# A change to a kernel

A Trainium2 kernel in raw Bass. Each change is traced through the code before it is run; then its result is given, and at the end why.

## The inputs

From the reference program:

~~~python
kernel_name = 'mk_xattn_ffn_d2_seqx_r4_91e8bc'
~~~

The reference program's inputs, by name, type and shape:

~~~text
x: float32 [4, 512, 512]
ctx_1024: float32 [4, 512, 256]
L0_xattn_in_proj_w: float32 [512, 256]
L0_xattn_conv_w: float32 [512, 1, 4]
L0_xattn_conv_b: float32 [512]
L0_xattn_x_proj_w: float32 [48, 512]
L0_xattn_dt_proj_w: float32 [512, 16]
L0_xattn_dt_proj_b: float32 [512]
L0_xattn_A_log: float32 [512, 16]
L0_xattn_D: float32 [512]
L0_ffn_Wr: float32 [512, 32]
L0_ffn_Wg: float32 [32, 512, 352]
L0_ffn_Wu: float32 [32, 512, 352]
L0_ffn_Wd: float32 [32, 352, 512]
L0_ffn_Wsg: float32 [512, 1408]
L0_ffn_Wsu: float32 [512, 1408]
L0_ffn_Wsd: float32 [1408, 512]
L0_ffn_Wse: float32 [512, 1]
L1_xattn_Wq: float32 [512, 512]
L1_xattn_bq: float32 [512]
L1_xattn_Wk: float32 [256, 512]
L1_xattn_bk: float32 [512]
L1_xattn_Wv: float32 [256, 512]
L1_xattn_bv: float32 [512]
L1_xattn_Wkv_dca: float32 [256, 1024]
L1_xattn_bkv_dca: float32 [1024]
L1_xattn_qn_w: float32 [32]
L1_xattn_qn_b: float32 [32]
L1_xattn_kn_w: float32 [32]
L1_xattn_kn_b: float32 [32]
L1_xattn_kn_dca_w: float32 [32]
L1_xattn_kn_dca_b: float32 [32]
L1_xattn_Wo: float32 [512, 512]
L1_xattn_bo: float32 [512]
L1_ffn_router_w: float32 [512, 32]
L1_ffn_router_bias: float32 [32]
L1_ffn_w_gate: float32 [32, 512, 256]
L1_ffn_w_up: float32 [32, 512, 256]
L1_ffn_w_down: float32 [32, 256, 512]
L1_ffn_sw_gate: float32 [512, 512]
L1_ffn_sw_up: float32 [512, 512]
L1_ffn_sw_down: float32 [512, 512]
~~~

## The kernel

This version passes the check below. Parts that the changes do not touch are left out, as marked.

~~~python
from contextlib import ExitStack
import numpy as np
import concourse.bass as bass
from concourse import mybir
F32 = mybir.dt.float32
BF16 = mybir.dt.bfloat16
I32 = mybir.dt.int32
ALU = mybir.AluOpType
ACT = mybir.ActivationFunctionType
AX_X = mybir.AxisListType.X
P = 128
B, S, H = 4, 512, 512
T = B * S
NT = T // P
TB = S // P
# ... lines 16 to 54 left out
    def sb(self, name, shape, dt=F32):
        return self.ctx.enter_context(self.nc.sbuf_tensor(name, shape, dt))
# ... lines 57 to 93 left out
            pool.iota(idx_i[:, :], [[CAP, E]], base=1, channel_multiplier=0).then_inc(filled, 1)
            pool.iota(tile_i[:, :], [[1, 2]], base=0, channel_multiplier=2).then_inc(filled, 1)
            pool.wait_ge(filled, 7)
            pool.affine_select(out=c["ident"][:, :], in_=c["ident"][:, :], compare_op=ALU.not_equal, fill=1.0,
                               base=0, pattern=[[-1, P]], channel_multiplier=1).then_inc(made, 1)
            pool.affine_select(out=tri_all[:, :], in_=tri_all[:, :], compare_op=ALU.is_gt, fill=0.0,
                               base=0, pattern=[[1, P]], channel_multiplier=-1).then_inc(made, 1)
        @block.vector
        def _(dve):
            dve.wait_ge(made, 2)
            dve.wait_ge(filled, 7)
            dve.tensor_copy(c["before_bf"][:, :], tri_all[:, :]).then_inc(cast, 1)
            dve.tensor_copy(c["slot0"][:, :], idx_i[:, :]).then_inc(cast, 1)
            dve.tensor_copy(c["tile_no"][:, :], tile_i[:, :]).then_inc(cast, 1)
def mamba_stage(nc, pl0, c, I, D, x):
    with ExitStack() as ctx:
        pl = Pools(nc, ctx)
        ctx.callback(pl.clear)
        RING = 4
        HB = TB // 2
        N_IT = B * NST
        w_in = pl.sb("w_in", [P, KC, H])
        w_xp = pl.sb("w_xp", [P, KH, XD])
        w_dt = pl.sb("w_dt", [RK, H])
        conv_w = pl.sb("conv_w", [P, TB, CONV])
        conv_b = pl.sb("conv_b", [P, TB])
        dt_b = pl.sb("dt_b", [P, TB])
        a_log = pl.sb("a_log", [P, NST, TB])
        a_neg = pl.sb("a_neg", [P, NST, TB])
        d_col = pl.sb("d_col", [P, TB])
        d_diag = pl.sb("d_diag", [P, TB, P])
        one = pl.sb("one", [P, 1])
# ... lines 126 to 131 stand in the diff
        dt = pl.sb("dt", [P, 2, TB, S])
        du = pl.sb("du", [P, 2, TB, S])
        e1 = pl.sb("e1", [P, TB, S])
        w1 = pl.sb("w1", [P, TB, S])
        gate = pl.sb("gate", [P, TB, S])
        dA = pl.sb("dA", [P, 2, TB, S])
        hs = pl.sb("hs", [P, 2, TB, S])
        hc = pl.sb("hc", [P, 2, TB, S])
        bcst = pl.sb("bcst", [P, RING, 2, S])
        st = pl.sb("st", [P, NT, 6])
        mv = pl.sb("mv", [P, NT, 2])
        ve = pl.sb("ve", [P, NT])
        rs = pl.sb("rs", [P, NT])
        nb = pl.sb("nb", [P, NT])
        ps_y = pl.ps("ps_y", [P, TB, S])
        ps_b = pl.ps("ps_b", [P, HB, S])
        ps_w = pl.ps("ps_w", [P, 2, S])
        sem = {n: pl.sem0("m_" + n) for n in (
# ... lines 150 to 156 stand in the diff
        half = lambda h: slice(h * HB, (h + 1) * HB)
        FILLS = (T + P) // P + 1 + n_zero
        def convolved(b, t):
            return t + 1 if b == 0 else TB * b - HB + t + 1
        with nc.Block() as block:
            @block.sync
            def _(sp):
                def context(b):
                    sp.dma_start(ctxT[:, :, :], I["ctxT"][:, b * S:(b + 1) * S].rearrange("(k p) n -> p k n", p=P))\
                      .then_inc(sem["ctxin"], 16)
                def spread(it):
                    b, n, q = it // NST, it % NST, it % RING
                    if it >= RING:
                        sp.wait_ge(sem["dBu"], 2 * (it - RING + 1))
                        sp.wait_ge(sem["hc"], 2 * (it - RING + 1))
                    for w in range(2):
                        r = b * 2 * NST + w * NST + n
                        sp.dma_start(bcst[:, q, w, :], D["bc"][r:r + 1, :].to_broadcast([P, S])).then_inc(bcin[q], 16)
                def rows_out(b):
                    sp.wait_ge(sem["xdc"], b + 1)
                    sp.dma_start(D["bc"][b * 2 * NST:(b + 1) * 2 * NST, :], xd[RK:XD, :]).then_inc(sem["bcout"], 16)
                    sp.wait_ge(sem["bcout"], 16 * (b + 1))
                sp.dma_start(w_in[:, :, :], I["in_projT"].rearrange("(k p) n -> p k n", p=P)).then_inc(sem["win"], 16)
                context(0)
                for dst, src in ((conv_w[:, :, :], I["conv_w"].rearrange("(t p) j -> p t j", p=P)),
                                 (conv_b[:, :], I["conv_b"]), (dt_b[:, :], I["dt_b"]),
                                 (d_col[:, :], I["d_col"]),
                                 (w_xp[:, :, :], I["x_projT"].rearrange("(k p) n -> p k n", p=P)),
                                 (w_dt[:, :], I["dt_projT"]),
                                 (a_log[:, :, :], I["a_log"].rearrange("p (n t) -> p n t", t=TB))):
                    sp.dma_start(dst, src).then_inc(sem["weights"], 16)
                sp.dma_start(x[:, :, :], I["x"].rearrange("(t p) h -> p t h", p=P)).then_inc(sem["xin"], 16)
# ... lines 189 to 201 left out
            def _(pool):
                def fill(i):
                    wide = bc(c["zeros"][:, :], 1, H // P)
                    if i <= (T + P) // P:
                        r = T + i * P
                        pool.dma_start(D["x0"][r:r + P, :].rearrange("p (c z) -> p c z", z=P), wide).then_inc(sem["zfill"], 16)
                    else:
                        r = (i - (T + P) // P - 1) * P
                        pool.dma_start(D["xs0"][r:r + P, 0:H].rearrange("p (c z) -> p c z", z=P), wide).then_inc(sem["zfill"], 16)
                        pool.dma_start(D["xs0"][r:r + P, H:], c["zeros"][:, 0:XW - H]).then_inc(sem["zfill"], 16)
                pool.wait_ge(sem["ve"], 1)
                pool.tensor_tensor(rs[:, :], ve[:, :], c["minus_half"][:, 0:NT], ALU.pow).then_inc(sem["rs"], 1)
                for it in range(N_IT):
# ... lines 215 to 218 left out
                    for h in range(2):
# ... lines 220 to 224 left out
                        pool.tensor_tensor(hc[:, it % 2, half(h), :], hs[:, it % 2, half(h), :],
                                           bc(bcst[:, q, 1, :], 1, HB), ALU.mult).then_inc(sem["hc"], 1)
                pool.wait_ge(sem["zfill"], 16 * (FILLS + n_zero))
            @block.scalar
            def _(act):
                def padded(b, ts):
                    for t in ts:
                        act.wait_ge(sem["inproj"], TB * b + t + 1)
                        if b == 1:
                            act.wait_ge(sem["tapped"], HB)
                        if b > 0:
                            act.wait_ge(sem["conv"], convolved(b - 1, t if b > 1 else HB - 1))
                        act.activation(xpad[:, t, CONV - 1:], ps_w[:, t % 2, :], ACT.Copy).then_inc(sem["xpadc"], 1)
                def inner(b, ts):
                    for t in ts:
                        if b == 0 and t >= HB:
                            act.wait_ge(sem["tapped"], t - HB + 1)
                            src = e1[:, t, :]
                        else:
                            act.wait_ge(sem["conv"], convolved(b, t))
                            src = ps_w[:, t % 2, :]
# ... lines 246 to 248 left out
                        act.activation(u[:, t, :], src, ACT.Silu, bias=conv_b[:, t:t + 1])\
                           .then_inc(sem["u"], 1)
                def gates(b):
                    act.wait_ge(sem["nb"], 1)
                    act.wait_ge(sem["rs"], 1)
                    if b > 0:
                        act.wait_ge(sem["tr"], TB * b)
                    for t in range(TB):
                        j = b * TB + t
                        act.activation(gate[:, t, :], x[:, j, :], ACT.Silu, scale=rs[:, j:j + 1],
                                       bias=nb[:, j:j + 1]).then_inc(sem["gate"], 1)
                def rows(b):
# ... lines 261 to 263 left out
                    act.activation(xd[:, :], ps_w[0:XD, 0, :], ACT.Copy).then_inc(sem["xdc"], 1)
                def steps(b, ts):
                    for t in ts:
                        act.wait_ge(sem["dtmm"], TB * b + t + 1)
                        if b > 0:
                            act.wait_ge(sem["soft"], TB)
                        if b > 1:
                            act.wait_ge(sem["dtsum"], TB * (b - 1))
                        act.activation(e1[:, t, :], ps_w[:, t % 2, :], ACT.Abs, bias=dt_b[:, t:t + 1])\
                           .then_inc(sem["abs"], 1)
                        act.activation(dt[:, b % 2, t, :], ps_w[:, t % 2, :], ACT.Relu, bias=dt_b[:, t:t + 1])\
                           .then_inc(sem["relu"], 1)
                def powers(b):
                    for t in range(TB):
                        act.wait_ge(sem["abs"], TB * b + t + 1)
                        act.activation(e1[:, t, :], e1[:, t, :], ACT.Exp, scale=-1.0).then_inc(sem["exp"], 1)
                def past_one(b):
                    for t in range(TB):
                        act.wait_ge(sem["exp"], TB * b + t + 1)
                        act.activation(w1[:, t, :], e1[:, t, :], ACT.Identity, bias=one[:, 0:1]).then_inc(sem["onep"], 1)
                def summed(b, ts):
                    for t in ts:
                        act.wait_ge(sem["dtsum"], TB * (b - 1) + t + 1)
                        act.activation(dt[:, b % 2, t, :], ps_w[:, t % 2, :], ACT.Copy).then_inc(sem["dt"], 1)
                def added(b, ts):
                    for t in ts:
                        act.wait_ge(sem["tr"], TB * b + t + 1)
                        act.activation(x[:, b * TB + t, :], ps_w[:, t % 2, :], ACT.Copy).then_inc(sem["xadd"], 1)
                def logs(b):
                    for t in range(TB):
                        act.wait_ge(sem["corr"], TB * b + t + 1)
                        act.activation(w1[:, t, :], w1[:, t, :], ACT.Ln).then_inc(sem["ln"], 1)
                act.wait_ge(sem["weights"], 16 * 7)
                act.activation(a_neg[:, :, :], a_log[:, :, :], ACT.Exp).then_inc(sem["aexp"], 1)
# ... lines 298 to 306 stand in the diff
                for it in range(N_IT):
                    b, n = it // NST, it % NST
                    if b > 0:
                        if n == 3:
                            added(b - 1, (0, 1))
                        if n == 4:
                            added(b - 1, (2, 3))
                    if b < B - 1:
                        if n == 6:
                            padded(b + 1, (0, 1))
                        if n == 7:
                            padded(b + 1, (2, 3))
                        if n == 8:
                            inner(b + 1, (0, 1))
                        if n == 9:
                            inner(b + 1, (2, 3))
                    if n == 10:
                        gates(b)
                    if b < B - 1:
                        if n == 10:
                            rows(b + 1)
                        if n == 11:
                            steps(b + 1, (0, 1))
                        if n == 12:
                            steps(b + 1, (2, 3))
                            powers(b + 1)
                            past_one(b + 1)
                        if n == 14:
                            logs(b + 1)
                        if n == 15:
                            summed(b + 1, range(TB))
                    for h in range(2):
                        if n == 0:
                            act.wait_ge(sem["dt"], TB * b + (h + 1) * HB)
                        if it >= 2:
                            act.wait_ge(sem["scan"], 2 * (it - 2) + h + 1)
                        for t in range(h * HB, (h + 1) * HB):
                            i = act.activation(dA[:, it % 2, t, 1:], dt[:, b % 2, t, 1:], ACT.Exp, scale=a_neg[:, n, t:t + 1])
                        i.then_inc(sem["dA"], 1)
            @block.vector
            def _(dve):
                dve.memset(xpad[:, :, 0:CONV - 1], 0.0).then_inc(sem["pad"], 1)
                dve.memset(dA[:, :, :, 0:1], 0.0).then_inc(sem["diag"], 1)
                dve.memset(one[:, :], 1.0).then_inc(sem["pad"], 1)
                dve.wait_ge(sem["weights"], 16 * 7)
                for t in range(TB):
                    for j in range(CONV):
                        dve.tensor_scalar(c_diag[:, t, j, :], c["ident"][:, :], conv_w[:, t, j:j + 1], None, ALU.mult)\
                           .then_inc(sem["diag"], 1)
                for t in range(TB):
                    dve.tensor_scalar(d_diag[:, t, :], c["ident"][:, :], d_col[:, t:t + 1], None, ALU.mult)\
                       .then_inc(sem["diag"], 1)
                dve.tensor_scalar(minus[:, :], c["ident"][:, :], -1.0, None, ALU.mult).then_inc(sem["diag"], 1)
                dve.wait_ge(sem["aexp"], 1)
                dve.tensor_scalar(a_neg[:, :, :], a_neg[:, :, :], -1.0, None, ALU.mult).then_inc(sem["aneg"], 1)
                def taps():
                    for t in range(HB, TB):
                        dve.wait_ge(sem["xpadc"], t + 1)
                        dve.tensor_scalar(e1[:, t, :], xpad[:, t, 0:S], conv_w[:, t, 0:1], None, ALU.mult).then_inc(sem["tap"], 1)
                        for j in range(1, CONV):
                            dve.wait_ge(sem["tap"], (t - HB) * (CONV - 1) + j)
# ... lines 368 to 377 stand in the diff
                    dve.wait_ge(sem["stats"], 2 * NT)
                    dve.tensor_scalar(ve[:, :], mv[:, :, 1], LN_EPS, None, ALU.add).then_inc(sem["ve"], 1)
                def offsets():
                    dve.wait_ge(sem["rs"], 1)
                    dve.scalar_tensor_tensor(out=nb[:, :], in0=mv[:, :, 0], scalar=-1.0, in1=rs[:, :],
                                             op0=ALU.mult, op1=ALU.mult).then_inc(sem["nb"], 1)
                def corrections(b, ts=range(TB)):
                    for t in ts if b == 0 else ():
                        dve.wait_ge(sem["exp"], TB * b + t + 1)
                        dve.tensor_scalar(w1[:, t, :], e1[:, t, :], 1.0, None, ALU.add).then_inc(sem["onep"], 1)
                    for t in ts:
                        dve.wait_ge(sem["onep"], TB * b + t + 1)
                        dve.scalar_tensor_tensor(out=e1[:, t, :], in0=w1[:, t, :], scalar=-1.0, in1=e1[:, t, :],
                                                 op0=ALU.add, op1=ALU.subtract).then_inc(sem["corr"], 1)
                def softened(ts):
                    for t in ts:
                        dve.wait_ge(sem["ln"], t + 1)
                        dve.tensor_tensor(e1[:, t, :], w1[:, t, :], e1[:, t, :], ALU.subtract).then_inc(sem["soft"], 1)
                def steps(b, ts=range(TB)):
                    for t in ts if b == 0 else ():
                        dve.wait_ge(sem["soft"], TB * b + t + 1)
                        dve.wait_ge(sem["relu"], TB * b + t + 1)
                        dve.tensor_tensor(dt[:, b % 2, t, :], dt[:, b % 2, t, :], e1[:, t, :], ALU.add)\
                           .then_inc(sem["dt"], 1)
                    for t in ts:
                        dve.wait_ge(sem["dt"], TB * b + t + 1)
                        dve.wait_ge(sem["u"], TB * b + t + 1)
                        dve.tensor_tensor(du[:, b % 2, t, :], dt[:, b % 2, t, :], u[:, t, :], ALU.mult)\
                           .then_inc(sem["du"], 1)
                def gated(b):
                    for t in range(TB):
                        dve.wait_ge(sem["gate"], TB * b + t + 1)
                        dve.wait_ge(sem["sum"], 2 * (NST * (b + 1) - 1) + t // HB + 1)
                        dve.tensor_tensor(gate[:, t, :], ps_y[:, t, :], gate[:, t, :], ALU.mult).then_inc(sem["yz"], 1)
                def added(b, ts):
                    for t in ts:
                        dve.wait_ge(sem["tr"], TB * b + t + 1)
                        xt = x[:, b * TB + t, :]
                        dve.tensor_tensor(xt, ps_w[:, t % 2, :], xt, ALU.add).then_inc(sem["xadd"], 1)
                def core(it, halves=range(2)):
                    b, n, q = it // NST, it % NST, it % RING
                    dve.wait_ge(bcin[q], 32 * (it // RING + 1))
                    for h in halves:
                        if it > 0 or h > 0:
                            dve.wait_ge(sem["scan"], 2 * it + h)
                        dve.tensor_tensor(ps_b[:, :, :], du[:, b % 2, half(h), :], bc(bcst[:, q, 0, :], 1, HB), ALU.mult)\
                           .then_inc(sem["dBu"], 1)
                        dve.wait_ge(sem["dBu"], 2 * it + h + 1)
                        dve.wait_ge(sem["dA"], 2 * it + h + 1)
                        if it >= 2:
                            dve.wait_ge(sem["hc"], 2 * (it - 2) + h + 1)
                        dve.tensor_tensor_scan(hs[:, it % 2, half(h), :].rearrange(flat),
                                               dA[:, it % 2, half(h), :].rearrange(flat),
# ... lines 431 to 447 stand in the diff
                        if n == 1:
                            gated(b - 1)
                    if b < B - 1:
                        if n == 13:
                            corrections(b + 1)
                        if n == 15:
                            steps(b + 1)
                    core(it)
                gated(B - 1)
                added(B - 1, range(TB))
            @block.tensor
            def _(pe):
                def project(b, ts):
                    pe.wait_ge(sem["ctxin"], 16 * (b + 1))
                    for t in ts:
                        if b == 0:
                            if t >= 2:
                                pe.wait_ge(sem["xpadc"], t - 1)
                        else:
                            pe.wait_ge(sem["xadd"], TB * (b - 1))
                            if t >= 2:
                                pe.wait_ge(sem["xpadc"], TB * b + t - 1)
                            else:
                                pe.wait_ge(sem["dt"], TB * b)
                        for k in range(KC):
                            i = pe.matmul(ps_w[:, t % 2, :], w_in[:, k, t * P:(t + 1) * P], ctxT[:, k, :],
                                          start=k == 0, stop=k == KC - 1)
                        i.then_inc(sem["inproj"], 1)
                def convolve(b, ts):
                    for t in ts:
                        pe.wait_ge(sem["xpadc"], TB * b + min(t + 3, TB))
                        if t >= 2:
                            pe.wait_ge(sem["u"], TB * b + t - 1)
                        for j in range(CONV):
                            i = pe.matmul(ps_w[:, t % 2, :], c_diag[:, t, j, :], xpad[:, t, j:j + S],
                                          start=j == 0, stop=j == CONV - 1)
                        i.then_inc(sem["conv"], 1)
                def rows(b):
                    pe.wait_ge(sem["u"], TB * (b + 1))
                    for k in range(KH):
                        i = pe.matmul(ps_w[0:XD, 0, :], w_xp[:, k, :], u[:, k, :], start=k == 0, stop=k == KH - 1)
                    i.then_inc(sem["xproj"], 1)
                def steps(b, ts):
                    pe.wait_ge(sem["xdc"], b + 1)
                    for t in ts:
                        if t >= 2:
                            pe.wait_ge(sem["relu"], TB * b + t - 1)
                        pe.matmul(ps_w[:, t % 2, :], w_dt[:, t * P:(t + 1) * P], xd[0:RK, :], start=True, stop=True)\
                          .then_inc(sem["dtmm"], 1)
                def through(b):
                    if b > 0:
                        pe.wait_ge(sem["yz"], TB * b)
                    for t in range(TB):
                        i = pe.matmul(ps_y[:, t, :], d_diag[:, t, :], u[:, t, :], start=True, stop=False,
                                      skip_group_check=True)
                    i.then_inc(sem["dterm"], 1)
                def turned(b, ls):
                    for lt in ls:
                        pe.wait_ge(sem["yz"], TB * (b + 1))
                        if lt >= 2:
                            pe.wait_ge(sem["xadd"], TB * b + lt - 1)
                        elif b < B - 1:
                            pe.wait_ge(sem["dt"], TB * (b + 2))
                        else:
                            pe.wait_ge(sem["xadd"], TB * b)
                        if b < B - 1:
                            pe.matmul(ps_w[:, lt % 2, :], c["ident"][:, :], x[:, b * TB + lt, :], start=True, stop=False,
                                      skip_group_check=True)
                        for t in range(TB):
                            if b < B - 1:
                                i = pe.matmul(ps_w[:, lt % 2, t * P:(t + 1) * P], gate[:, t, lt * P:(lt + 1) * P],
                                              c["ident"][:, :], start=False, stop=t == TB - 1, skip_group_check=True)
                            else:
                                i = pe.transpose(ps_w[:, lt % 2, t * P:(t + 1) * P], gate[:, t, lt * P:(lt + 1) * P],
                                                 c["ident"][:, :])
                        i.then_inc(sem["tr"], 1)
                def softplus(b, ts):
                    for t in ts:
                        pe.wait_ge(sem["relu"], TB * (b + 1))
                        pe.wait_ge(sem["corr"], TB * b + t + 1)
                        pe.wait_ge(sem["ln"], TB * b + t + 1)
                        if t >= 2:
                            pe.wait_ge(sem["dt"], TB * b + t - 1)
                        pe.matmul(ps_w[:, t % 2, :], c["ident"][:, :], dt[:, b % 2, t, :], start=True, stop=False)
                        pe.matmul(ps_w[:, t % 2, :], minus[:, :], e1[:, t, :], start=False, stop=False)
                        pe.matmul(ps_w[:, t % 2, :], c["ident"][:, :], w1[:, t, :], start=False, stop=True)\
                          .then_inc(sem["dtsum"], 1)
                def total(it):
                    for h in range(2):
                        pe.wait_ge(sem["hc"], 2 * it + h + 1)
                        for t in range(h * HB, (h + 1) * HB):
# ... lines 539 to 546 left out
                convolve(0, range(HB))
                rows(0)
                steps(0, range(TB))
                through(0)
                for it in range(N_IT):
# ... lines 552 to 558 left out
                    if b < B - 1:
# ... lines 560 to 569 left out
                        if n == 9:
                            steps(b + 1, (0, 1))
                        if n == 10:
                            steps(b + 1, (2, 3))
# ... lines 574 to 578 left out
def select(dve, pause, step, ts, vals, m8, k, W, seg, gt, eq, cnt, cum):
    flat = "p t e -> p (t e)"
    at = slice(ts[0], ts[-1] + 1)
    gt, eq, cum, seg, cnt = gt[:, at, :], eq[:, at, :], cum[:, at, :], seg[:, at, :], cnt[:, at]
    pause()
    for j in ts:
        step(dve.max(m8[:, j, :], vals[:, j, :]), wait=j == ts[-1])
    vals = vals[:, at, :]
    kth = bc(m8[:, at, k - 1], 2, W)
    step(dve.tensor_tensor(gt, vals, kth, ALU.is_gt), wait=False)
    step(dve.tensor_tensor(eq, vals, kth, ALU.is_equal))
    step(dve.tensor_reduce(cnt, gt, AX_X, ALU.add), wait=False)
# ... lines 591 to 595 left out
def route_stage(nc, c, I, D, x, L, route, ahead=None, out=None):
    K, FS = (K0, FS0) if L == 0 else (K1, FS1)
# ... lines 598 to 604 left out
    with ExitStack() as ctx:
        pl = Pools(nc, ctx)
        ctx.callback(pl.clear)
        sb = lambda n, shape, dt=F32: pl.sb(R + n, shape, dt)
# ... lines 609 to 619 left out
        if L == 0:
            st = sb("st", [P, TB, 6])
# ... lines 622 to 642 left out
        earlier = sb("earlier", [P, NT, E], BF16)
# ... lines 644 to 650 left out
        if L == 1:
            bias = route["bias"]
# ... lines 653 to 673 left out
        sem = {n: pl.sem(R + n) for n in (
            "win", "winfirst", "wdin", "wrin", "stats", "ve", "rs", "xn", "tr", "xnT", "logits", "lgT", "back", "lg", "centred", "score", "gate",
            "chain", "sel", "pos", "idx", "g", "u", "sg", "h", "down", "xadd", "eid", "eidout", "iota", "ones", "seg", "xout", "ahead")}
# ... lines 677 to 682 left out
        with nc.Block() as block:
            @block.sync
            def _(sp):
# ... lines 686 to 691 left out
                if L == 0:
# ... lines 693 to 696 left out
                    for b in range(B):
                        sp.wait_ge(sem["xadd"], 1 + TB * (b + 1))
# ... lines 699 to 728 left out
                else:
# ... lines 730 to 735 left out
                    for b in range(B):
                        sp.wait_ge(sem["xadd"], 1 + TB * (b + 1))
# ... lines 738 to 765 left out
            def _(act):
                def turned(b):
                    for t in range(b * TB, (b + 1) * TB):
                        act.wait_ge(sem["tr"], 1 + t + 1)
# ... lines 770 to 797 left out
                if L == 0:
# ... lines 799 to 801 left out
                    act.activation(sc[:, :, :], sc[:, :, :], ACT.Exp).then_inc(sem["score"], 1)
# ... lines 803 to 806 left out
            def _(dve):
# ... lines 808 to 816 left out
                def statistics(b):
                    for j in range(TB):
                        if b > 0:
                            dve.wait_ge(sem["stats"], 1 + 2 * TB * b)
                        dve.bn_stats(st[:, j, :], x[:, b * TB + j, :]).then_inc(sem["stats"], 1)
                    dve.wait_ge(sem["stats"], 1 + 2 * TB * b + TB)
                    for j in range(TB):
                        if b >= 2:
                            dve.wait_ge(sem["xn"], 1 + TB * (b - 1))
                        dve.bn_aggr(mv[:, b % 2, j, :], st[:, j, :]).then_inc(sem["stats"], 1)
                    dve.wait_ge(sem["stats"], 1 + 2 * TB * (b + 1))
                    if b >= 2:
                        dve.wait_ge(sem["rs"], 1 + b - 1)
                    dve.tensor_scalar(ve[:, b % 2, :], mv[:, b % 2, :, 1], LN_EPS, None, ALU.add).then_inc(sem["ve"], 1)
                def normalised(b):
                    if L == 0:
                        dve.wait_ge(sem["rs"], 1 + b + 1)
                    for j in range(TB):
                        t = b * TB + j
                        mean, scale = (mv[:, b % 2, j, 0:1], rs[:, b % 2, j:j + 1]) if L == 0 else \
                            (route["ln"][:, t, 0:1], route["ln"][:, t, 2:3])
                        dve.tensor_scalar(xn[:, t, 0:H], x[:, t, :], mean, scale,
# ... lines 839 to 877 left out
                def add_shared(b):
                    for j in range(TB):
                        dve.wait_ge(sem["down"], 1 + TB * b + j + 1)
                        xt = x[:, b * TB + j, :]
                        if L == 0:
                            dve.scalar_tensor_tensor(out=xt, in0=ps_t[:, j % 2, :], scalar=gate[:, b * TB + j:b * TB + j + 1],
                                                     in1=xt, op0=ALU.mult, op1=ALU.add).then_inc(sem["xadd"], 1)
                        else:
                            dve.tensor_tensor(xt, ps_t[:, j % 2, :], xt, ALU.add).then_inc(sem["xadd"], 1)
                if L == 0:
                    statistics(0)
                for b in range(B):
                    if L == 0 and b + 1 < B:
                        statistics(b + 1)
# ... lines 892 to 906 left out
                else:
                    four = sb_[:, :, :].rearrange("p t (g i) -> p (t g) i", i=GR // 2)
                    for half in (range(0, NT // 2), range(NT // 2, NT)):
# ... lines 910 to 912 left out
                        step(dve.tensor_tensor(sb_[:, at, :], sc[:, at, :], bc(bias[:, :], 1, NT // 2), ALU.add))
# ... lines 914 to 1001 left out
            def _(pe):
                if L == 0:
                    pe.wait_ge(sem["wrin"], 1 + 16)
                def turn(b):
                    for t in range(b * TB, (b + 1) * TB):
# ... lines 1007 to 1011 left out
                        i.then_inc(sem["tr"], 1)
# ... lines 1013 to 1042 left out
                def down(b):
                    pe.wait_ge(sem["h"], 1 + FC * (b + 1))
                    for j in range(TB):
                        pe.wait_ge(sem["xadd"], 1 + (TB * b + j - 1 if j >= 2 else TB * b))
# ... lines 1047 to 1071 left out
def attention_tiles(pl, xnT, x):
# ... lines 1073 to 1093 left out
    for n, shape in (("hw", [P, 6]), ("hb", [P, 1]), ("one", [P, HD]), ("mix", [P, P])):
# ... lines 1095 to 1108 left out
def expert_stage0(nc, c, I, D, x, A, first, xs):
# ... lines 1110 to 1121 left out
    with ExitStack() as ctx:
        pl = Pools(nc, ctx)
# ... lines 1124 to 1147 left out
        wk, bk, wq, bq, kT, kd, dv, hw, hb, one, mix = (A[n] for n in ("wk", "bk", "wq", "bq", "kT0", "kd", "dv", "hw", "hb",
                                                                       "one", "mix"))
# ... lines 1150 to 1157 left out
        sem = {n: pl.sem0("e0_" + n) for n in (
            "in0", "in1", "in2", "row0", "row1", "row2", "row3", "hin", "maskin", "tr", "xsT", "g", "u", "sg", "h", "htr", "hT",
# ... lines 1160 to 1174 left out
        with nc.Block() as block:
# ... lines 1176 to 1195 left out
            def _(pool):
# ... lines 1197 to 1202 left out
                pool.memset(one[:, :], 1.0).then_inc(sem["const"], 1)
# ... lines 1204 to 1241 left out
            def _(act):
# ... lines 1243 to 1247 left out
                def empty(t):
# ... lines 1249 to 1253 left out
                    act.activation(yo[:, t % RING, :], ps_o[:, t % 2, :], ACT.Copy, scale=wrow[:, t % RING, :]).then_inc(sem["yo"], 1)
# ... lines 1255 to 1261 left out
                def keys(j):
                    name = ("KT", j)
                    landed(act, name)
                    emptied(act.activation(kT[:, :, j * P:(j + 1) * P], ps_a[:, bank(name), :].rearrange("p (g s) -> p g s", s=P),
                                           ACT.Identity, bias=one[:, 0:1]), name)
                def dca_keys():
# ... lines 1268 to 1270 left out
                    emptied(act.activation(kdt, ps_a[:, bank(name), 0:NG * B * DCA].rearrange("p (g b s) -> p g b s", g=NG, b=B),
                                           ACT.Identity, bias=hw[:, 5:6], scale=hw[:, 4:5]), name)
# ... lines 1273 to 1286 left out
            def _(dve):
                def turned_rows(t):
                    dve.wait_ge(sem["tr"], t + 1)
# ... lines 1290 to 1334 left out
                def head_in(name):
# ... lines 1336 to 1341 left out
                    bias = bk[0:top, :] if name[0] == "K" else bkd[0:top, :]
                    emptied(dve.tensor_tensor(hd[0:top, n % HR, :, :].rearrange(f3), ps_a[0:top, bank(name), :], bias, ALU.add), name)
# ... lines 1344 to 1414 left out
            def _(pe):
                half = lambda z: slice(z * CAP, (z + 1) * CAP)
                ident = c["ident"]
                def turn_rows(t):
# ... lines 1419 to 1424 left out
                    i.then_inc(sem["tr"], 1)
# ... lines 1426 to 1512 left out
def expert_stage1(nc, c, I, D, x, ends, W, out):
    with ExitStack() as ctx:
        pl = Pools(nc, ctx)
# ... lines 1516 to 1540 left out
        sem = {n: pl.sem("e1_" + n) for n in ("ids", "w0", "w1", "w2", "w3", "ready", "tr", "xsT", "gu", "sg", "h",
# ... lines 1542 to 1547 left out
        with nc.Block() as block:
# ... lines 1549 to 1568 left out
            def _(pool):
# ... lines 1570 to 1581 left out
                def reload(t, q):
                    hold(pool, sem["tr"], 1 + t + 1, c["held"])
# ... lines 1584 to 1600 left out
            def _(act):
# ... lines 1602 to 1605 left out
                def empty(t, q, first=False):
# ... lines 1607 to 1610 left out
                    act.activation(yo[:, q % RING, :], ps_o[:, q % 2, :], ACT.Copy, scale=wrow[:, q % RING, :])\
# ... lines 1612 to 1627 left out
            def _(dve):
                def turned_rows(t, q):
                    dve.wait_ge(sem["tr"], 1 + t + 1)
# ... lines 1631 to 1666 left out
                dve.wait_ge(sem["tr"], 1 + 1)
# ... lines 1668 to 1674 left out
            def _(pe):
                def turn_rows(q, landed_count):
# ... lines 1677 to 1679 left out
                    j.then_inc(sem["tr"], 1)
# ... lines 1681 to 1721 left out
def attention_stage(nc, c, I, D, x, A, ln1, wr1, bias1):
# ... lines 1723 to 1765 left out
    with ExitStack() as ctx:
        pl = Pools(nc, ctx)
        ctx.callback(pl.clear)
        sb = lambda n, shape, dt=F32: pl.sb("a_" + n, shape, dt)
# ... lines 1770 to 1775 left out
        wk, bk, wq, bq, kd, dv, hw, one, mix = (A[n] for n in ("wk", "bk", "wq", "bq", "kd", "dv", "hw", "one", "mix"))
# ... lines 1777 to 1780 left out
        st = sb("st", [P, TB, 6])
# ... lines 1782 to 1802 left out
        sem = {n: pl.sem0("a_" + n) for n in (
            "win", "wvin", "ctx0", "ctx1", "summed", "meaned", "vefirst", "rsfirst",
            "stats", "ve", "rs", "xn", "full0", "full1", "free0", "free1", "cent", "sq", "var", "root", "rstd", "hn",
            "sdmax", "sdsub", "sdexp", "sdsum", "sdinv",
            "pd", "zfill", "s1", "max", "s2", "exp", "add", "acc", "recip", "scaledo", "bias", "last", "lastve", "lastrs", "router")}
        xin = [pl.sem0(f"a_xin{b}") for b in range(B)]
# ... lines 1809 to 1823 left out
        with nc.Block() as block:
            @block.sync
            def _(sp):
# ... lines 1827 to 1829 left out
                def row_in(b):
                    sp.dma_start(x[:, b * TB:(b + 1) * TB, :], D["x0"][b * S:(b + 1) * S, :].rearrange("(t p) h -> p t h", p=P))\
                      .then_inc(xin[b], 16)
# ... lines 1833 to 1847 left out
                for b in range(B):
# ... lines 1849 to 1851 left out
                    with sp.Fori(0, NSLOT1 // (B * P)) as i:
                        slots = D["xs1"][bass.ds((b * (NSLOT1 // (B * P)) + i) * P, P), :]
                        sp.dma_start(slots[:, 0:H].rearrange("p (c z) -> p c z", z=P),
                                     bc(c["zeros"][:, :], 1, H // P)).then_inc(sem["zfill"], 16)
                        sp.dma_start(slots[:, H:], c["zeros"][:, 0:XW - H]).then_inc(sem["zfill"], 16)
                sp.wait_ge(sem["router"], 32)
                sp.wait_ge(sem["zfill"], 32 * (NSLOT1 // P))
            @block.gpsimd
            def _(pool):
# ... lines 1861 to 1878 left out
                def biased(b):
# ... lines 1880 to 1882 left out
                    pool.tensor_tensor(xb, xb, bc(bo[:, :], 1, TB), ALU.add).then_inc(sem["bias"], 1)
                def add_first(G):
                    pool.wait_ge(sem["exp"], 2 * (TB * G + 2))
# ... lines 1886 to 1888 left out
                        .then_inc(sem["add"], 1)
                def add_second(G):
                    pool.wait_ge(sem["exp"], 2 * (TB * G + 3))
                    pool.wait_ge(sem["add"], G + 1)
# ... lines 1893 to 1899 left out
                for b in range(1, B):
                    pool.wait_ge(xin[b], 16)
# ... lines 1902 to 1934 left out
            def _(act):
# ... lines 1936 to 1945 left out
                def keys(b, j):
# ... lines 1947 to 1950 left out
                    emptied(act.activation(kT[b % 2][:, :, j * P:(j + 1) * P],
                                           ps[:, bank(name), :].rearrange("p (g s) -> p g s", s=P), ACT.Identity,
                                           bias=one[:, 0:1]), name)
                def queries(b, j):
# ... lines 1955 to 1959 left out
                    emptied(act.activation(rawq[:, :, j * P:(j + 1) * P],
                                           ps[:, bank(name), :].rearrange("p (g s) -> p g s", s=P), ACT.Identity,
                                           bias=hw[:, 1:2], scale=hw[:, 0:1]), name)
# ... lines 1963 to 1998 left out
                def powers_d(b):
                    act.wait_ge(sem["sdsub"], 2 * (b + 1))
                    act.activation(sd[:, :, :, :], sd[:, :, :, :], ACT.Exp).then_inc(sem["sdexp"], 1)
                def exponentials(i):
# ... lines 2003 to 2006 left out
                    for z in range(2):
                        at = pair_bank(2, i, z)
                        act.wait_ge(sem["s2"], HG * i + 2 * z + 2)
                        act.activation(pt[0:top, i % SLOTS, 2 * z:2 * z + 2, :], ps[0:top, at:at + 2, :], ACT.Exp)\
                           .then_inc(sem["exp"], 1)
# ... lines 2012 to 2086 left out
            def _(dve):
                meant = [0]
                def first_statistics(h):
# ... lines 2090 to 2093 left out
                    for j in two:
                        dve.wait_ge(sem["summed"], j + 1)
                        dve.bn_stats(st[:, j, :], x[:, j, :]).then_inc(sem["stats"], 1)
                    dve.wait_ge(sem["stats"], TB * h + 2)
                    for j in two:
                        dve.bn_aggr(mv[:, 0, j, :], st[:, j, :]).then_inc(sem["stats"], 1)
                    dve.wait_ge(sem["stats"], TB * (h + 1))
                    at = slice(two[0], two[-1] + 1)
                    dve.tensor_scalar(ve[:, at], mv[:, 0, at, 1], LN_EPS, None, ALU.add).then_inc(sem["vefirst"], 1)
                def statistics(b):
                    dve.wait_ge(xsum[b], 16)
                    for j in range(TB):
                        dve.wait_ge(sem["vefirst"], 2)
                        if b > 1:
                            dve.wait_ge(sem["ve"], b - 1)
                        dve.bn_stats(st[:, j, :], x[:, b * TB + j, :]).then_inc(sem["stats"], 1)
                    dve.wait_ge(sem["stats"], 2 * TB * b + TB)
                    for j in range(TB):
                        dve.bn_aggr(mv[:, b % 2, j, :], st[:, j, :]).then_inc(sem["stats"], 1)
                    dve.wait_ge(sem["stats"], 2 * TB * (b + 1))
                    dve.wait_ge(sem["rsfirst"], 2)
                    if b > 1:
                        dve.wait_ge(sem["rs"], b - 1)
                    dve.tensor_scalar(ve[:, :], mv[:, b % 2, :, 1], LN_EPS, None, ALU.add).then_inc(sem["ve"], 1)
# ... lines 2118 to 2127 left out
                def head_in(name):
# ... lines 2129 to 2133 left out
                    bias = {"K": bk, "Q": bq}[name[0]]
                    i = dve.tensor_tensor(hd[:, h % HR, :, :].rearrange(f3), ps[:, bank(name), :], bias[:, :], ALU.add)
# ... lines 2136 to 2195 left out
                def residual(b, j):
                    name = ("WO", b, j)
                    landed(dve, name)
                    dve.wait_ge(sem["bias"], b + 1)
                    xt = x[:, b * TB + j, :]
                    emptied(dve.tensor_tensor(xt, ps[:, bank(name), :], xt, ALU.add), name)
                def measured(b, j):
                    taken(dve, ("WO", b, j))
                    if b > 0:
                        dve.wait_ge(sem["lastve"], b)
                    dve.bn_stats(st1[:, j, :], x[:, b * TB + j, :]).then_inc(sem["last"], 1)
# ... lines 2207 to 2249 left out
                for i in range(NU):
# ... lines 2251 to 2267 left out
                    if n == 2:
# ... lines 2269 to 2272 left out
                        if more:
                            statistics(b + 1)
# ... lines 2275 to 2321 left out
                    if n in (9, 10, 13):
                        maxima(i + LEAD)
                        if b > 0:
                            residual(b - 1, {9: 0, 10: 1, 13: 3}[n])
                            if n == 10:
                                measured(b - 1, 0)
                    if n == 11:
                        shifted(b, 3)
                        maxima(i + LEAD)
                        if b > 0:
                            residual(b - 1, 2)
                            measured(b - 1, 1)
                        inverted(b, 2)
                    if n == 12:
# ... lines 2336 to 2338 left out
                        if b > 0:
                            measured(b - 1, 2)
                    if n == 14:
                        maxima(i + LEAD)
                        if b > 0:
                            measured(b - 1, 3)
# ... lines 2345 to 2352 left out
                for j in range(TB):
                    residual(B - 1, j)
                    if j > 0:
                        measured(B - 1, j - 1)
                measured(B - 1, TB - 1)
                spread(B - 1)
            @block.tensor
            def _(pe):
# ... lines 2361 to 2457 left out
                def vacant(which, i, z):
                    r = pair_no[which, i, z]
                    if r >= 3:
                        kind, u, y = pairs[r - 3]
                        pe.wait_ge(sem["max"] if kind == 1 else sem["exp"], 2 * u + y + 1)
# ... lines 2463 to 2473 left out
                def total(b, g):
# ... lines 2475 to 2478 left out
                    pe.wait_ge(sem["exp"], 2 * TB * (G + 1))
                    for part in range(2):
                        for hh in range(HG):
                            if part == 0:
                                w, src = one[:, :], acc[:, hh, :]
                            else:
                                w, src = one[0:KT, :], pt[0:KT, (TB * G + TB - 1) % SLOTS, hh, :]
# ... lines 2486 to 2624 left out
def program(nc, I, out, upto=9):
    with ExitStack() as ctx:
        pl = Pools(nc, ctx)
# ... lines 2628 to 2640 left out
        with ExitStack() as held:
            shared = Pools(nc, held)
            xnT0 = shared.sb("r0_xnT", [P, B, KH, S])
            A = attention_tiles(shared, xnT0, x)
# ... lines 2645 to 2660 left out
        if upto >= 5:
            route1 = {"ln": ln1, "wr": wr1, "bias": bias1, "scat": pl.sb("scat1", [P, NT, K1], I32), "ends": pl.sb("ends", [1, 1 + E], I32)}
# ... lines 2663 to 2673 left out
def layouts(a):
    f = np.ascontiguousarray
    col = lambda v: f(v.reshape(TB, P).T)
    i = {"x": f(a["x"].reshape(T, H)), "ctxT": f(a["ctx_1024"].reshape(T, DM).T),
         "in_projT": f(a["L0_xattn_in_proj_w"].T), "x_projT": f(a["L0_xattn_x_proj_w"].T),
         "dt_projT": f(a["L0_xattn_dt_proj_w"].T), "conv_w": f(a["L0_xattn_conv_w"].reshape(H, CONV)),
         "conv_b": col(a["L0_xattn_conv_b"]), "dt_b": col(a["L0_xattn_dt_proj_b"]), "d_col": col(a["L0_xattn_D"]),
# ... lines 2681 to 2703 left out
    I = {k: nc.dram_tensor("in_" + k, v.shape, mybir.dt.from_np(v.dtype), kind="ExternalInput").ap()
         for k, v in host.items()}
# ... lines 2706 to 2709 left out
~~~

## The check

Each version is built for the chip and then run in the instruction-level simulator with its race detector on. The run must end, and the outputs must be finite and agree with the reference within bounds. A version can fail by a data race, a semaphore race, a deadlock, NaN or inf, wrong values, a read of memory that it has not written, or a refusal by the build. The simulator fills memory that was never written with NaN and refuses most reads of bytes that still belong to an earlier tile.

## Change 1, to the kernel above

~~~diff
--- before.py
+++ after.py
@@ -126,6 +126,7 @@
         minus = pl.sb("minus", [P, P])
         c_diag = pl.sb("c_diag", [P, TB, CONV, P])
         ctxT = pl.sb("ctxT", [P, KC, S])
+        warm = pl.sb("warm", [P, 1])
         xpad = pl.sb("xpad", [P, TB, S + CONV - 1])
         u = pl.sb("u", [P, TB, S])
         xd = pl.sb("xd", [XD, S])
@@ -150,7 +151,7 @@
             "win", "weights", "xin", "ctxin", "pad", "aexp", "aneg", "diag", "inproj", "xpadc", "conv", "u", "xproj",
             "xdc", "bcout", "bcin0", "bcin1", "bcin2", "bcin3", "dtmm", "abs", "relu", "exp", "onep", "corr", "ln",
             "soft", "dtsum", "dt", "du", "dA", "dBu", "scan", "hc", "dterm", "sum", "stats", "ve", "rs", "nb", "gate", "yz",
-            "tr", "xadd", "zfill", "tap", "tapped")}
+            "tr", "xadd", "warm", "zfill", "tap", "tapped")}
         bcin = [sem[f"bcin{q}"] for q in range(RING)]
         n_zero = NSLOT0 // P
         flat = "p t s -> p (t s)"
@@ -298,9 +299,13 @@
                 act.wait_ge(sem["pad"], 2)
                 padded(0, range(TB))
                 inner(0, range(TB))
+                act.activation(warm[:, :], one[:, :], ACT.Exp).then_inc(sem["warm"], 1)
                 rows(0)
-                steps(0, range(TB))
-                powers(0)
+                for t in range(TB):
+                    act.wait_ge(sem["dtmm"], t + 1)
+                    act.activation(e1[:, t, :], ps_w[:, t % 2, :], ACT.Abs, bias=dt_b[:, t:t + 1]).then_inc(sem["abs"], 1)
+                    act.wait_ge(sem["abs"], t + 1)
+                    act.activation(e1[:, t, :], e1[:, t, :], ACT.Exp, scale=-1.0).then_inc(sem["exp"], 1)
                 logs(0)
                 act.wait_ge(sem["aneg"], 1)
                 act.wait_ge(sem["diag"], 1)
@@ -368,10 +373,16 @@
                             dve.scalar_tensor_tensor(out=e1[:, t, :], in0=xpad[:, t, j:j + S], scalar=conv_w[:, t, j:j + 1],
                                                      in1=e1[:, t, :], op0=ALU.mult, op1=ALU.add)\
                                .then_inc(sem["tap"] if j < CONV - 1 else sem["tapped"], 1)
+                def rectified(ts):
+                    for t in ts:
+                        dve.wait_ge(sem["abs"], t + 1)
+                        dve.tensor_scalar(dt[:, 0, t, :], ps_w[:, t % 2, :], dt_b[:, t:t + 1], 0.0, ALU.add, ALU.max)\
+                           .then_inc(sem["relu"], 1)
+                def measured(js):
+                    dve.wait_ge(sem["xin"], 16)
+                    for j in js:
+                        dve.bn_stats(st[:, j, :], x[:, j, :]).then_inc(sem["stats"], 1)
                 def statistics():
-                    dve.wait_ge(sem["xin"], 16)
-                    for j in range(NT):
-                        dve.bn_stats(st[:, j, :], x[:, j, :]).then_inc(sem["stats"], 1)
                     dve.wait_ge(sem["stats"], NT)
                     for j in range(NT):
                         dve.bn_aggr(mv[:, j, :], st[:, j, :]).then_inc(sem["stats"], 1)
@@ -431,17 +442,21 @@
                                                ps_b[:, :, :].rearrange(flat), 0.0, ALU.mult, ALU.add)\
                            .then_inc(sem["scan"], 1)
                 taps()
-                statistics()
+                measured(range(0, 12))
                 for h in range(2):
+                    rectified(range(h * HB, (h + 1) * HB))
                     corrections(0, range(h * HB, (h + 1) * HB))
-                offsets()
                 for h in range(2):
                     softened(range(h * HB, (h + 1) * HB))
                     steps(0, range(h * HB, (h + 1) * HB))
                     dve.wait_ge(sem["du"], (h + 1) * HB)
                     core(0, [h])
+                measured(range(12, NT))
+                statistics()
                 for it in range(1, N_IT):
                     b, n = it // NST, it % NST
+                    if it == 3:
+                        offsets()
                     if b > 0:
                         if n == 0:
                             dve.wait_ge(sem["du"], TB * (b + 1))
~~~

### Trace

1. Diff inventory.
 - Hunk 1: new SBUF tile `warm`, `[P, 1]` F32.
 - Hunk 2: new semaphore `warm`.
 - Hunk 3 (ACT): a one-column Exp from `one` into `warm`. `steps(0)` and `powers(0)` become one loop of Abs and Exp on `e1`, reading `ps_w` banks t%2; the ACT Relu of batch 0 goes.
 - Hunk 4 (DVE): `rectified` writes `dt[:, 0, t]` and increments `relu`; `measured` takes bn_stats out of `statistics`.
 - Hunk 5 (DVE): order becomes taps, measured 0..11, rectify and correct per half, soften/steps/core(0), measured 12..15, statistics; `offsets()` moves to it == 3.

2. `warm` tile and instruction. Is `one` written first? DVE increments `pad` for the `xpad` memset and for `one[:, :]`. ACT has passed `act.wait_ge(sem["pad"], 2)`, and only those two increments reach 2, so the read is ordered. The input is 128 x 1 and the output 128 x 1. Nothing reads `warm`, and nothing else writes it. The growth is 4 bytes of payload a partition; the total cannot be formed because `Pools` contents and several tiles are left out.

3. Semaphore `warm` is incremented and never waited on. Could its clear by `pl.clear` race? The printed callback runs after the `with nc.Block()` body has closed. The batch-3 `added` on DVE already raises `xadd` to 16, while the largest printed PE wait on it is `TB * b + lt - 1` = 14, so late increments with no printed consumer are present in the same set. The clear code itself is left out, as is the semaphore count of the program, so a small doubt remains.

4. ACT loop of batch 0. Waits removed with `steps(0)`: only `dtmm >= t + 1` applied for b = 0, and it is kept. Trip t=0: dtmm 1, Abs from bank 0 into `e1[0]`, abs 1, own wait abs 1, Exp in place, exp 1. The explicit wait closes the same-engine read-after-write. t=3: dtmm 4, abs 4, exp 4. `e1[2]` and `e1[3]` held convolution taps read by `inner`; can Abs overwrite them early? PE `rows(0)` waits `u >= 4`, then xproj, xdc and dtmm follow, so those reads have ended.

5. PSUM banks. PE `steps(0)` at t=2 waits `relu >= 1`, at t=3 `relu >= 2`. With `relu` now from DVE, does that still cover ACT's Abs read? `rectified` waits `abs >= t + 1` before the read that raises relu to t+1, so relu 1 means both bank-0 readers are done. DVE and ACT on one bank: DVE reads tile 0 in bank 0 after abs 1. ACT meanwhile works on SBUF and then on bank 1; its next bank-0 read needs dtmm 3, which needs relu 1. Same for bank 1 with relu 2. For t=2 and t=3, no later PE write lands until `project(1)` at t<2 waits `dt >= 4`; DVE `steps(0)` waits `relu >= t + 1` before each dt, so all four reads are over.

6. Operands of `tensor_scalar(dt, ps_w, dt_b[:, t:t+1], 0.0, add, max)`: one PSUM tensor, one pointer scalar in SBUF, one immediate. VectorE reads PSUM and writes F32 to SBUF, legal. `dt_b` arrives under `weights`; DVE waited `16 * 7` = all seven loads earlier in its stream. The value is max(x + b, 0), which equals Relu with bias.

7. Two engines now raise `relu`: DVE for 1..4, ACT for 5..16. Can an ACT increment be counted for a DVE one? ACT's first `steps(1)` comes at it=11, after its own `dt >= 4` wait in it=0, h=1. dt 4 follows DVE's wait on relu 4. Hence 5 cannot occur before 4 is in. PE's wait `relu >= 5` is then unambiguous, and `softplus(1)` asks for 8.

8. Deadlock walk. DVE: taps need xpadc 3 and 4 from ACT `padded(0)`; measured 0..11 needs xin 16, issued by SP straight after the weight loads. rectified(0,1) waits abs 1, 2; ACT needs dtmm 1, 2 only. corrections(0,1) waits exp 1, 2. ACT abs 3 waits dtmm 3, PE waits relu 1: already given. abs 4 needs dtmm 4 and relu 2. Then corrections 2,3. ACT `logs(0)` waits corr 1..4, DVE `softened` waits ln 1..4, and steps raise dt. No cycle: rectified of half 1 is before any wait on `ln`.

9. core(0,[0]) waits dA 1; ACT waits dt 2 and prior aneg and diag, early DVE increments. core(0,[1]) waits scan 1 and dA 2. Neither waits on `hc`, which matters because Pool stands at `pool.wait_ge(sem["ve"], 1)` until `statistics()` runs. That comes right after core(0): stats is 12, then 16 after measured 12..15, the wait `NT` = 16 passes, 16 aggregations bring 32, and `ve` is written. All sixteen `st` rows are written before the first bn_aggr. ACT may run dA for it=1 freely; for it=2 it waits scan 1.

10. Pool then gives rs 1 and enters its `hc` loop. core(1) on DVE needs no hc; core(2) waits hc 1 and 2, available after rs. Does `offsets()` at it=3 block? Its wait is rs 1, already implied by hc 1 on the same Pool stream behind it, and the explicit wait is there anyway. Its `mv` read is backed by the earlier `stats >= 32` wait. `nb` comes before core(3). ACT's `gates(0)` at n=10 waits nb 1 and rs 1; by then DVE has needed only dA up to it=3 to issue offsets. SP's ring reuse at it=4 waits dBu 2 and hc 2, both reachable.

11. Does the late read of `x` rows 12..15 meet a write? The first writes to `x` are `added(0)` at it=19, after gates(0), which follow ve, rs and nb. ACT's writes, to rows 0..11, are closed by `act.wait_ge(sem["nb"], 1)`; rows 12..15 are written only by DVE's own `added(B - 1)`, behind DVE's `stats` waits.

12. `e1` and `w1` in batch 0: corrections wait exp per tile, then onep before reading `w1`; ACT Ln waits corr; softened waits ln. ACT's batch-1 Abs into `e1` waits soft 4, and ACT's dt 4 wait covers the read of `e1` by the dt add. dt add against rectified on the same queue is separated by `relu >= t + 1`, which matters since the Trainium skill's VectorE page warns that DRAIN does not make same-engine reads safe.

13. Weighing. No printed line breaks an order, count or shape. The riskiest new access is DVE's read of `ps_w[:, t % 2, :]` beside ACT and PE, closed by `dve.wait_ge(sem["abs"], t + 1)` and PE's `relu` wait. The remaining doubt is the unwaited `warm` semaphore and hidden allocation limits. The forecast is a pass.

Verdict before the run: it passes the check (chance of passing: 88 in 100).

### Result

The version passed the check. It also gave the right result on a Trainium2 chip.

## Why change 1 passed

A near version failed with a data race:

~~~text
PsumBankConflict: PSUM bank conflict (core 0): Activation READ(ps_w) and the earlier DVE READ(ps_w) both use PSUM bank 6, partitions 0-31, and nothing orders them: the earlier instruction is DVE instruction #49 and engine Activation is only synchronized with DVE instructions through #36.
[cut]
~~~

From that version to this one:

~~~diff
--- before.py
+++ after.py
@@ -376,5 +376,5 @@
                 def rectified(ts):
                     for t in ts:
-                        dve.wait_ge(sem["dtmm"], t + 1)
+                        dve.wait_ge(sem["abs"], t + 1)
                         dve.tensor_scalar(dt[:, 0, t, :], ps_w[:, t % 2, :], dt_b[:, t:t + 1], 0.0, ALU.add, ALU.max)\
                            .then_inc(sem["relu"], 1)
@@ -508,5 +508,4 @@
                         if t >= 2:
                             pe.wait_ge(sem["relu"], TB * b + t - 1)
-                            pe.wait_ge(sem["abs"], TB * b + t - 1)
                         pe.matmul(ps_w[:, t % 2, :], w_dt[:, t * P:(t + 1) * P], xd[0:RK, :], start=True, stop=True)\
                           .then_inc(sem["dtmm"], 1)
~~~

Relu for batch 0 moved from ACT to DVE. Two engines now read the same `ps_w` bank for each tile: ACT's Abs, and DVE's `tensor_scalar` in `rectified`. The line that holds it is `dve.wait_ge(sem["abs"], t + 1)`: DVE reads tile t only after its Abs has completed. On the other side, ACT returns to a bank at t + 2, behind `dtmm`. PE raises that only after `pe.wait_ge(sem["relu"], TB * b + t - 1)`, so after DVE's read.

In the near version `rectified` waited on `dtmm`, the count ACT waits on too, so both could read one bank at once. The message reports this: Activation READ and DVE READ of `ps_w`, bank 6, "nothing orders them". Likely the pair is Abs and `rectified` on an even tile. PE's extra `abs` wait there kept PE from overwriting, but did not order the readers. Here it is not needed, because `relu` t + 1 implies `abs` t + 1.

The rule comes from the message and the Trainium skill's PSUM page. On trn2, ScalarE and VectorE reading one bank and quadrant together raises a collision and mostly returns wrong data. The near version on a chip: not run.

The trace in hindsight. The forecast was right. Step 5 decided it: it takes both banks, treats two readers as a conflict, and closes them with `abs` and `relu`; step 13 names the same access as the riskiest.

Step 10 is false in "DVE has needed only dA up to it=3 to issue offsets". `offsets()` stands before `core(3)`, so DVE has needed `dA` only through it=2, a count of 6. The conclusion stands.

The counts in steps 3, 7, 9 and 11 hold: `xadd` 16 against 14, `relu` 1 to 4 from DVE and 5 to 16 from ACT, `stats` 16 then 32, and `added(0)` first at it=19.

Step 3 rested partly on left-out clear code, and step 2 left the space total open. The pass settles both doubts.

To carry over. When part of the work on a PSUM tile moves to a second engine, check that the two engines' reads of the bank are ordered with each other, not only each behind the matmul. Also check that the count which frees the bank implies that both reads are done.
